# A change to a kernel

A Trainium2 kernel in Tile for eight cores. Each change is traced through the code before it is run; then its result is given, and at the end why.

## The inputs

From the reference program:

~~~python
kernel_name = 'mk_sandwich_d1_jaxref_r4_d23767'
_drawn_inputs = setup_float32
def setup_float32(seed: int=0):
    np.random.seed(seed)
    _w = jnp.asarray
    def _L0_attn_setup():
        import jax, jax.numpy as jnp
        import numpy as np
        def log_g(x):
            return jnp.where(x >= 0, jnp.log(jax.nn.relu(x) + 0.5), -jax.nn.softplus(-x))
        key = jax.random.key(0)
        k1, k2, k3 = jax.random.split(key, 3)
        B, S, D = (4, 1024, 512)
        D_INNER = int(D * 1.5)
        x = jax.random.normal(k1, (B, S, D), dtype=jnp.float32)
        w_hg = jax.random.normal(k2, (D, 2 * D_INNER), dtype=jnp.float32) * D ** (-0.5)
        w_out = jax.random.normal(k3, (D_INNER, D), dtype=jnp.float32) * D_INNER ** (-0.5)
        return {'x': x, 'w_hg': w_hg, 'w_out': w_out}
    _L0_attn_in = _L0_attn_setup()
    def _L0_ffn_setup():
        import jax, jax.numpy as jnp
        import numpy as np
        NUM_EXPERTS = 8
        TOP_K = 2
        EMB = 512
        MLP = 1024
        B, S = (4, 256)
        key = jax.random.key(0)
        ks = jax.random.split(key, 5)
        scale_x = 1.0
        return {'x': jax.random.normal(ks[0], (B, S, EMB), dtype=jnp.float32), 'gate_kernel': jax.random.normal(ks[1], (EMB, NUM_EXPERTS), dtype=jnp.float32) / np.sqrt(EMB), 'w0_kernel': jax.random.normal(ks[2], (NUM_EXPERTS, EMB, MLP), dtype=jnp.float32) / np.sqrt(EMB), 'w1_kernel': jax.random.normal(ks[3], (NUM_EXPERTS, EMB, MLP), dtype=jnp.float32) / np.sqrt(EMB), 'wo_kernel': jax.random.normal(ks[4], (NUM_EXPERTS, MLP, EMB), dtype=jnp.float32) / np.sqrt(MLP)}
    _L0_ffn_in = _L0_ffn_setup()
    _d = {'L0_attn_x': _L0_attn_in['x'], 'L0_attn_w_hg': _L0_attn_in['w_hg'], 'L0_attn_w_out': _L0_attn_in['w_out'], 'L0_ffn_gate_kernel': _L0_ffn_in['gate_kernel'], 'L0_ffn_w0_kernel': _L0_ffn_in['w0_kernel'], 'L0_ffn_w1_kernel': _L0_ffn_in['w1_kernel'], 'L0_ffn_wo_kernel': _L0_ffn_in['wo_kernel']}
    _x0 = _d['L0_attn_x']
    _d['L0_attn_x'] = jax.random.normal(jax.random.fold_in(jax.random.key(0), 1), (2, 1024, 512), dtype=_x0.dtype)
    del _x0
    return _d
def setup_float32(seed=0):
    import zlib
    import numpy as np
    out = dict(_drawn_inputs(seed))
    spreads = {}
    factors = {}
    for name, (base, spread) in spreads.items():
        noise = np.random.default_rng([zlib.crc32(name.encode()), seed]).standard_normal(out[name].shape)
        drawn = base * np.exp(spread * noise) if base else spread * noise
        out[name] = jnp.asarray(drawn.astype(out[name].dtype))
    for name, factor in factors.items():
        out[name] = (out[name] * factor).astype(out[name].dtype)
    return out
def setup_inputs():
    return {k: jnp.asarray(v).astype(jnp.bfloat16) for k, v in setup_float32(0).items()}
~~~

## The kernel

This version passes the check below.

~~~python
import numpy as np
from concourse import dve_ops, mybir
import concourse.bass as bass
from concourse.libnrt import PhysicalAddress, get_dma_mask_from_physical, logical_to_physical_core_id
BF = mybir.dt.bfloat16
F16 = mybir.dt.float16
F32 = mybir.dt.float32
I32 = mybir.dt.int32
U32 = mybir.dt.uint32
ALU = mybir.AluOpType
ACT = mybir.ActivationFunctionType
ET = mybir.EngineType
RG = [list(range(8))]
EPS = 1e-5
DEPTH = 4
NE = 4
W = 512
BIG = 3.38e38
YW = 1024 + W
def input_shard_spec():
    return {
        "L0_attn_x": ("core_a", ("core_b", "hbm"), None),
        "L0_ffn_w0_kernel": ("hbm", None, None),
        "L0_ffn_w1_kernel": ("hbm", None, None),
        "L0_ffn_wo_kernel": ("hbm", None, None),
    }
def kernel(tc, ins, outs):
    nc = tc.nc
    pe = nc.tensor
    x_in = ins["L0_attn_x"]
    whg_in = ins["L0_attn_w_hg"]
    wout_in = ins["L0_attn_w_out"]
    g_in = ins["L0_ffn_gate_kernel"]
    w0_in, w1_in, wo_in = ins["L0_ffn_w0_kernel"], ins["L0_ffn_w1_kernel"], ins["L0_ffn_wo_kernel"]
    out = outs[0]
    ctab = np.zeros((8, 20), np.float32)
    for c in range(8):
        for s in range(8):
            m = 1.0 if (s // 4 == c // 4 and s % 4 < c % 4) else 0.0
            ctab[c, s] = m
            ctab[c, 8 + s] = 1.0 - m
        ctab[c, 16:20] = NE * (c % 2) + np.arange(NE)
    ctab_t = nc.inline_tensor(ctab, name="ctab")
    sb_cm = tc.sbuf_pool(name="sb", bufs=1)
    sb = sb_cm.__enter__()
    at_cm = tc.sbuf_pool(name="at", bufs=1)
    ps_cm = tc.psum_pool(name="ps", bufs=1)
    ps = ps_cm.__enter__()
    at = at_cm.__enter__()
    chain = []
    def load(dst, src):
        d = nc.sync.dma_start(out=dst, in_=src)
        if len(chain) >= DEPTH:
            tc.add_manual_dep(d.ins, chain[-DEPTH].ins.name, mybir.DependencyInfo(mybir.DependencyClass.Sync, mybir.DependencyReason.DATA), reason="pace")
        chain.append(d)
    x_sb = sb.tile([128, 2, 512], BF, name="x_sb")
    nc.sync.dma_start(out=x_sb[:, 0], in_=x_in[0, 0:128])
    nc.scalar.dma_start(out=x_sb[:, 1], in_=x_in[0, 128:256])
    whg = at.tile([128, 4, 1536], BF, name="whg")
    whg_v = whg_in.rearrange("(k p) e -> p k e", p=128)
    for lo in (0, 384):
        nc.sync.dma_start(out=whg[:, :, lo:lo + 384], in_=whg_v[:, :, lo:lo + 384])
        nc.sync.dma_start(out=whg[:, :, 768 + lo:1152 + lo], in_=whg_v[:, :, 768 + lo:1152 + lo])
    wout = at.tile([128, 6, 512], BF, name="wout")
    nc.sync.dma_start(out=wout[:], in_=wout_in.rearrange("(k p) d -> p k d", p=128))
    gk = sb.tile([128, 4, 8], BF, name="gk")
    nc.sync.dma_start(out=gk[:], in_=g_in.rearrange("(k p) e -> p k e", p=128))
    pid = nc.sync.partition_id()
    cm = sb.tile([128, 20], F32, name="cm")
    nc.sync.dma_start(out=cm[:], in_=ctab_t[bass.ds(pid, 1), :].to_broadcast([128, 20]))
    wts, walls = [], []
    for e in range(NE):
        wall = sb.tile([128, 24, 512], BF, name=f"wall_{e}")
        walls.append(wall)
        w0 = wall[:, 0:8].rearrange("p (k a) m -> p k (a m)", a=2)
        w1 = wall[:, 8:16].rearrange("p (k a) m -> p k (a m)", a=2)
        wo = wall[:, 16:24]
        for dst, srcw in ((w0, w0_in[e]), (w1, w1_in[e]), (wo, wo_in[e])):
            n = dst.shape[1]
            sv = srcw.rearrange("(k p) m -> p k m", p=128)
            for q in range(4):
                load(dst[:, q * n // 4:(q + 1) * n // 4], sv[:, q * n // 4:(q + 1) * n // 4])
        wts.append((w0, w1, wo))
    hb = [ps.tile([128, 512], F32, name=f"hb{i}") for i in range(4)]
    yb = [ps.tile([128, 512], F32, name=f"yb{i}") for i in range(2)]
    G = ps.tile([128, 512], F32, name="G")
    CP = ps.tile([128, 512], F32, name="CP")
    H0 = CP[:].bitcast(F16)[:, 0:512].rearrange("p (a b) -> p a b", a=4)
    H = [H0, yb[1][:].bitcast(F16)[:, 0:512].rearrange("p (a b) -> p a b", a=4)]
    zb = sb.tile([128, 512], BF, name="zb")
    nc.vector.memset(zb[:], 0.0)
    def warm(n, rhs):
        for _ in range(n):
            pe.matmul(hb[3][:, 0:rhs.shape[1]], zb[:, 0:128], rhs, start=True, stop=True, skip_group_check=True)
    pe.matmul(G[:], zb[:, 0:128], zb[:], start=True, stop=True, skip_group_check=True)
    warm(8, zb[:])
    tiny = sb.tile([128, 1], F32, name="tiny")
    nc.vector.memset(tiny[:], 0.0)
    nc.scalar.activation(tiny[:], tiny[:], ACT.Sigmoid)
    nhalf = sb.tile([128, 1], F32, name="nhalf")
    nc.vector.memset(nhalf[:], -0.5)
    ebase = sb.tile([128, 4], F32, name="ebase")
    nc.vector.memset(ebase[:], float(np.e))
    mone = sb.tile([128, 4], F32, name="mone")
    nc.vector.memset(mone[:], -1.0)
    zeros = sb.tile([128, 256], F32, name="zeros")
    nc.vector.memset(zeros[:], 0.0)
    onesf = sb.tile([128, 9], F32, name="onesf")
    nc.vector.memset(onesf[:], 1.0)
    ones16 = sb.tile([128, 128], F16, name="ones16")
    nc.gpsimd.memset(ones16[:], 1.0)
    id16 = sb.tile([128, 128], F16, name="id16")
    nc.gpsimd.affine_select(out=id16[:], in_=ones16[:], pattern=[[-1, 128]], compare_op=ALU.is_equal, fill=0.0, base=0, channel_multiplier=1)
    ones = sb.tile([128, 128], BF, name="ones")
    nc.gpsimd.memset(ones[:], 1.0)
    tri = sb.tile([128, 128], BF, name="tri")
    nc.gpsimd.affine_select(out=tri[:], in_=ones[:], pattern=[[1, 128]], compare_op=ALU.is_gt, fill=0.0, base=0, channel_multiplier=-1)
    idb = sb.tile([128, 128], BF, name="idb")
    nc.gpsimd.affine_select(out=idb[:], in_=ones[:], pattern=[[-1, 128]], compare_op=ALU.is_equal, fill=0.0, base=0, channel_multiplier=1)
    def rstd(mv, nm):
        rs = sb.tile([128, 1], F32, name=f"rs_{nm}")
        ve = sb.tile([128, 1], F32, name=f"ve_{nm}")
        nc.vector.tensor_scalar(out=ve[:], in0=mv[:, 1:2], scalar1=EPS, scalar2=None, op0=ALU.add)
        nc.gpsimd.tensor_tensor(out=rs[:], in0=ve[:], in1=nhalf[:], op=ALU.pow)
        return rs
    def stats(srcap, nm):
        st = sb.tile([128, 6], F32, name=f"st_{nm}")
        mv = sb.tile([128, 2], F32, name=f"mv_{nm}")
        nc.vector.bn_stats(st[:], srcap)
        nc.vector.bn_aggr(mv[:], st[:])
        return mv, rstd(mv, nm)
    x1s = sb.tile([128, 2, 512], F32, name="x1s")
    x2n = sb.tile([128, 2, 512], F16, name="x2n")
    xpe = sb.tile([128, 2, 512], F16, name="xpe")
    ypo = sb.tile([128, 2, 512], BF, name="ypo")
    ype = sb.tile([128, 2, 512], BF, name="ype")
    xo = sb.tile([128, 2, 512], BF, name="xo")
    every = walls[0][:, 0:16].rearrange("p (r t) d -> p r t d", t=2)
    recv = sb.tile([48, 256], F16, name="recv")
    shift = sb.tile([128, 2], F32, name="shift")
    posm = sb.tile([128, 4, NE], F32, name="posm")
    w12 = sb.tile([128, 4, 2], F32, name="w12")
    slot = sb.tile([128, 4, 2], F32, name="slot")
    cnt_i = sb.tile([1, 16], I32, name="cnt_i")
    off_i = sb.tile([1, 8], I32, name="off_i")
    yp = sb.tile([128, 4, YW], BF, name="yp")
    yp3 = walls[1][:, 16:20]
    mkz = sb.tile([128, 8, NE], BF, name="mkz")
    nc.vector.memset(mkz[:], 0.0)
    sA = sb.tile([128, 6, 9], F32, name="sA")
    sH = sb.tile([128, 6, 9], F32, name="sH")
    nc.vector.memset(sA[:], 0.0)
    nc.vector.memset(sH[:], 0.0)
    def to_pair(cc, dst, srcap, sem):
        for arm in tc.SwitchCoreId([ET.Pool], n=128):
            pa = PhysicalAddress.from_phys(arm.pa.phys ^ 1)
            cc.remote_dma(dst, srcap, remote_sem=sem, pid=pa.pnc, routing_id=pa.rid, dma_engine_mask=0xFFFF)
        cc.wait_inc(sem, 16, acquire=[dst])
    cc_cm = tc.collective(replica_groups=RG, shared_outs=[recv[:], xpe[:]], sems=3)
    cc = cc_cm.__enter__()
    xnT = at.tile([128, 4, 256], F16, name="xnT")
    for t in range(2):
        mv, rs = stats(x_sb[:, t], f"x{t}")
        xn = sb.tile([128, 512], F16, name=f"xn{t}")
        nc.vector.tensor_scalar(out=xn[:], in0=x_sb[:, t], scalar1=mv[:, 0:1], scalar2=rs[:], op0=ALU.subtract, op1=ALU.mult)
        for k in range(4):
            pe.transpose(H[t][:, k], xn[:, k * 128:(k + 1) * 128], id16[:])
        (nc.scalar.copy if t == 0 else nc.vector.tensor_copy)(xnT[:, :, t * 128:(t + 1) * 128], H[t])
    hl = at.tile([128, 6, 256], F16, name="hl")
    Ac = at.tile([128, 6, 256], F16, name="Ac")
    with tc.sbuf_pool(name="sc", bufs=3) as sc:
        A_, S_, V_ = {}, {}, {}
        def scanA(j):
            nc.vector.tensor_tensor_scan(out=Ac[:, j], data0=A_[j][:], data1=zeros[:], initial=1.0, op0=ALU.mult, op1=ALU.add)
        def scanH(j):
            nc.vector.tensor_tensor_scan(out=hl[:, j], data0=A_[j][:], data1=V_[j][:], initial=0.0, op0=ALU.mult, op1=ALU.add)
        def gv(j):
            hg, sg, g = S_[j]
            if j in VEC:
                nc.vector.scalar_tensor_tensor(out=g[:], in0=hg[:, 0], scalar=0.5, in1=sg[:, 0], op0=ALU.add, op1=ALU.max)
            v = sc.tile([128, 256], F32, name="v")
            nc.gpsimd.tensor_tensor(out=v[:], in0=g[:], in1=sg[:, 1], op=ALU.mult)
            V_[j] = v
        VEC = (0, 4, 5)
        order = {0: ["A0", "g0"], 1: ["A1", "h0"], 2: ["A2", "h1"], 3: ["A3", "h2"], 4: ["g4", "A4"], 5: ["g5", "h3", "A5", "h4", "h5"]}
        with tc.manual_schedule(engines={ET.DVE}):
            for j in range(6):
                hg = hb[j % 4][:].rearrange("p (s c) -> p s c", s=2)
                for s in range(2):
                    for k in range(4):
                        pe.matmul(hg[:, s], whg[:, k, s * 768 + j * 128:s * 768 + (j + 1) * 128], xnT[:, k], start=(k == 0), stop=(k == 3), skip_group_check=True)
                a = sc.tile([128, 256], F32, name="a", bufs=6)
                nc.scalar.activation(a[:], hg[:, 1], ACT.Sigmoid, scale=-1.0)
                A_[j] = a
                sg = sc.tile([128, 2, 256], F32, name="sg")
                g = sc.tile([128, 256], F32, name="g")
                S_[j] = (hg, sg, g)
                if j not in VEC:
                    rl = sc.tile([128, 256], F32, name="rl")
                    ng = sc.tile([128, 256], F32, name="ng")
                    nc.scalar.activation(ng[:], hg[:, 0], ACT.Relu, scale=-1.0)
                    nc.scalar.activation(rl[:], hg[:, 0], ACT.Relu)
                    nc.scalar.activation(sg[:, 1], hg[:, 1], ACT.Sigmoid)
                    nc.scalar.activation(sg[:, 0], ng[:], ACT.Sigmoid, scale=-1.0)
                    nc.gpsimd.tensor_tensor(out=g[:], in0=rl[:], in1=sg[:, 0], op=ALU.add)
                    gv(j)
                else:
                    last_a = nc.scalar.activation(sg[:], hg, ACT.Sigmoid)
                for op in order[j]:
                    {"A": scanA, "h": scanH, "g": gv}[op[0]](int(op[1]))
    pe.transpose(H0[0:6, 0], Ac[:, :, 255], id16[:])
    pe.transpose(H0[0:6, 1], hl[:, :, 255], id16[:])
    endsT = sb.tile([6, 256], F16, name="endsT")
    ecp = nc.vector.tensor_copy(endsT[:], H0[0:6, 0:2].rearrange("p a b -> p (a b)"))
    warm(12, hl[:, 5])
    inc = cc.remote_dma_broadcast_einops(recv[:], endsT[:], remote_sem=cc.sems[0], repeat="R p f -> S (R p) f")
    cc.wait_inc(cc.sems[0], inc, acquire=[recv[:]])
    def later(ins_):
        tc.add_manual_dep(ins_.ins, ecp.ins.name, mybir.DependencyInfo(mybir.DependencyClass.Sync, mybir.DependencyReason.DATA), reason="idle time")
    iota1 = sb.tile([128, 512], F16, name="iota1")
    later(nc.gpsimd.iota(iota1[:], pattern=[[1, 512]], base=1, channel_multiplier=0, allow_small_or_imprecise_dtypes=True))
    iota10 = sb.tile([128, 1024], F16, name="iota10")
    later(nc.gpsimd.iota(iota10[:], pattern=[[1, 1024]], base=1, channel_multiplier=0, allow_small_or_imprecise_dtypes=True))
    sp = nc.scalar.activation(tiny[:], tiny[:], ACT.Silu)
    tc.add_manual_dep(sp.ins, last_a.ins.name, mybir.DependencyInfo(mybir.DependencyClass.Sync, mybir.DependencyReason.DATA), reason="table")
    yz = nc.scalar.copy(yp[:].rearrange("p d (a b) -> p (d a) b", b=512), zb[:].unsqueeze(1).to_broadcast([128, 12, 512]))
    tc.add_manual_dep(yz.ins, last_a.ins.name, mybir.DependencyInfo(mybir.DependencyClass.Sync, mybir.DependencyReason.DATA), reason="idle time")
    for t in range(2):
        for j in range(6):
            pe.matmul(yb[t][:], hl[:, j, t * 128:(t + 1) * 128], wout[:, j], start=(j == 0), stop=False, skip_group_check=True)
    for i in range(2):
        pe.transpose(H0[:, i, 0:48], recv[:, i * 128:(i + 1) * 128], id16[0:48, 0:48])
    for _ in range(6):
        pe.matmul(hb[3][:], recv[:, 0:128], zb[0:48, :], start=True, stop=True, skip_group_check=True)
    rv = [H0[:, i, 0:48].rearrange("p (r i) -> p i r", r=8) for i in range(2)]
    cm_m = cm[:, 0:8].unsqueeze(1).to_broadcast([128, 6, 8])
    cm_n = cm[:, 8:16].unsqueeze(1).to_broadcast([128, 6, 8])
    nc.vector.tensor_tensor(out=sA[:, :, 1:9], in0=rv[0], in1=cm_n, op=ALU.max)
    nc.vector.tensor_tensor(out=sH[:, :, 1:9], in0=rv[1], in1=cm_m, op=ALU.mult)
    hin = sb.tile([128, 6, 9], F32, name="hin")
    nc.vector.tensor_tensor_scan(out=hin[:].rearrange("p a b -> p (a b)"), data0=sA[:].rearrange("p a b -> p (a b)"), data1=sH[:].rearrange("p a b -> p (a b)"), initial=0.0, op0=ALU.mult, op1=ALU.add)
    Ah = at.tile([128, 6, 256], F16, name="Ah")
    for j in range(6):
        if True:
            nc.vector.tensor_scalar(out=Ah[:, j], in0=Ac[:, j], scalar1=hin[:, j, 8:9], scalar2=None, op0=ALU.mult)
    for t in range(2):
        for j in range(6):
            pe.matmul(yb[t][:], Ah[:, j, t * 128:(t + 1) * 128], wout[:, j], start=False, stop=(j == 5), skip_group_check=True)
    warm(14, Ah[:, 5])
    x2T = at.tile([128, 4, 4, 128], F16, name="x2T")
    lps = [hb[0][:, 0:8], hb[1][:, 0:8], hb[2][:, 0:8], G[:, 0:8]]
    def logits(t, srcap, eng):
        for k in range(4):
            pe.transpose(H[t % 2][:, k], srcap[:, k * 128:(k + 1) * 128], id16[:])
        eng(x2T[:, t], H[t % 2])
        for k in range(4):
            pe.matmul(lps[t], x2T[:, t, k], gk[:, k], start=(k == 0), stop=(k == 3), skip_group_check=True)
    def bn(t, srcap, nm):
        st = sb.tile([128, 6], F32, name=f"st_{nm}{t}")
        nc.vector.bn_stats(st[:], srcap)
        return st
    def ag(t, st, nm):
        mv = sb.tile([128, 2], F32, name=f"mv_{nm}{t}")
        nc.vector.bn_aggr(mv[:], st[:])
        return mv, rstd(mv, f"{nm}{t}")
    def resid(t, rs):
        nc.vector.scalar_tensor_tensor(out=x1s[:, t], in0=yb[t][:], scalar=rs[:], in1=x_sb[:, t], op0=ALU.mult, op1=ALU.add)
    def norm(t, mv2, rs2):
        nc.vector.tensor_scalar(out=x2n[:, t], in0=x1s[:, t], scalar1=mv2[:, 0:1], scalar2=rs2[:], op0=ALU.subtract, op1=ALU.mult)
    with tc.manual_schedule(engines={ET.DVE, ET.Pool}):
        h0 = ag(0, bn(0, yb[0][:], "o"), "o")
        h1 = ag(1, bn(1, yb[1][:], "o"), "o")
        resid(0, h0[1])
        y0 = bn(0, x1s[:, 0], "y")
        resid(1, h1[1])
        y0 = ag(0, y0, "y")
        y1 = ag(1, bn(1, x1s[:, 1], "y"), "y")
        norm(0, *y0)
        norm(1, *y1)
    to_pair(cc, xpe[:, 0], x2n[:, 0], cc.sems[1])
    to_pair(cc, xpe[:, 1], x2n[:, 1], cc.sems[2])
    for t, hh in ((0, h0), (1, h1)):
        nc.gpsimd.tensor_tensor(out=shift[:, t:t + 1], in0=hh[0][:, 0:1], in1=hh[1][:], op=ALU.mult)
    for t in range(2):
        logits(t, x2n[:, t], nc.scalar.copy)
    logits(2, xpe[:, 0], nc.scalar.copy)
    warm(8, x2n[:, 1, 0:256])
    logits(3, xpe[:, 1], nc.vector.tensor_copy)
    for _ in range(4):
        pe.matmul(hb[3][:], x2T[:, 3, 3], zb[:], start=True, stop=True, skip_group_check=True)
    mx = sb.tile([128, 4, 8], F32, name="mx")
    ix = sb.tile([128, 4, 8], U32, name="ix")
    with tc.manual_schedule(engines={ET.DVE}):
        for t in range(3):
            nc.vector.max(mx[:, t], lps[t])
        for t in range(3):
            nc.vector.max_index(ix[:, t], mx[:, t], lps[t])
        nc.vector.max(mx[:, 3], lps[3])
        nc.vector.max_index(ix[:, 3], mx[:, 3], lps[3])
    dd = sb.tile([128, 4], F32, name="dd")
    nc.gpsimd.tensor_tensor(out=dd[:], in0=mx[:, :, 1], in1=mx[:, :, 0], op=ALU.subtract)
    nc.gpsimd.tensor_tensor(out=dd[:], in0=ebase[:], in1=dd[:], op=ALU.pow)
    den = sb.tile([128, 4], F32, name="den")
    nc.gpsimd.tensor_scalar(out=den[:], in0=dd[:], scalar1=1.0, scalar2=None, op0=ALU.add)
    nc.gpsimd.tensor_tensor(out=w12[:, :, 0], in0=den[:], in1=mone[:], op=ALU.pow)
    nc.gpsimd.tensor_tensor(out=w12[:, :, 1], in0=dd[:], in1=w12[:, :, 0], op=ALU.mult)
    mjj = sb.tile([128, 4, 2, NE], BF, name="mjj")
    nc.vector.tensor_tensor(out=mjj[:], in0=cm[:, 16:20].unsqueeze(1).unsqueeze(1).to_broadcast([128, 4, 2, NE]), in1=ix[:, :, 0:2].unsqueeze(3).to_broadcast([128, 4, 2, NE]), op=ALU.is_equal)
    mk = mkz[:, 4:8]
    nc.vector.tensor_tensor(out=mk, in0=mjj[:, :, 0], in1=mjj[:, :, 1], op=ALU.add)
    rp = G[:, 32:52].rearrange("p (t e) -> p t e", t=5)
    for s_ in range(1, 5):
        pe.matmul(rp, ones[:], mkz[:, 4 - s_:9 - s_], start=(s_ == 1), stop=False, skip_group_check=True)
    pe.matmul(rp[:, 0:4], tri[:], mk, start=False, stop=True, skip_group_check=True)
    for _ in range(4):
        pe.matmul(hb[3][0:32, :], mkz[:].rearrange("p a b -> p (a b)"), zb[:], start=True, stop=True, skip_group_check=True)
    nc.vector.scalar_tensor_tensor(out=posm[:], in0=rp[:, 0:4], scalar=1.0, in1=mk, op0=ALU.add, op1=ALU.mult)
    nc.vector.tensor_scalar(out=cnt_i[:, 0:4], in0=rp[0:1, 4], scalar1=1.0, scalar2=None, op0=ALU.max)
    rsb = sb.tile([128, 5, NE], F32, name="rsb")
    nc.vector.tensor_copy(rsb[:], rp)
    xt = [x2n[:, 0], x2n[:, 1], xpe[:, 0], xpe[:, 1]]
    cc_cm.__exit__(None, None, None)
    at_cm.__exit__(None, None, None)
    ff_cm = tc.sbuf_pool(name="ff", bufs=2)
    ff = ff_cm.__enter__()
    srs = {}
    def shapes(eng, first, cols, n, top, nm):
        regs = [eng.alloc_register(f"{nm}{i}") for i in range(n)]
        eng.load(regs, cnt_i[0:1, cols:cols + n])
        for i in range(n):
            c = eng.snap(regs[i], min_val=1, max_val=top)
            sr = eng.shape_register(first + i)
            eng.move_shape([sr], [[(1, c), (1, 1), (1, 1), (1, 1)]])
            srs[eng, first + i] = sr
    def dyn(eng, i, ap):
        return ap.shape_from_register(srs[eng, i])
    shapes(pe, 0, 0, 1, W, "cntp")
    shapes(nc.scalar, 0, 0, 4, W, "cnta")
    gb = [yb[0], yb[1], G, CP]
    lb = hb + [G]
    lbn = [0]
    def onehots(e):
        P = [ff.tile([128, W], BF, name=f"P{t}") for t in range(4)]
        for t in range(4):
            o, i = P[t][:], iota1[:]
            if e in (1, 2):
                o, i = dyn(nc.vector, e, o), dyn(nc.vector, e, i)
            nc.vector.tensor_scalar(out=o, in0=i, scalar1=posm[:, t, e:e + 1], scalar2=None, op0=ALU.is_equal)
        return P
    def gather(e, P, d, xg):
        z = gb[d if e == 0 else d % 2]
        for t in range(4):
            pe.matmul(dyn(pe, e, z[:]), xt[t][:, d * 128:(d + 1) * 128], dyn(pe, e, P[t][:]), start=(t == 0), stop=(t == 3), skip_group_check=True)
        if e == 0 or d % 2 == 0:
            nc.scalar.activation(dyn(nc.scalar, e, xg[:, d]), dyn(nc.scalar, e, z[:]), ACT.Copy)
        else:
            nc.vector.tensor_copy(dyn(nc.vector, e, xg[:, d]), dyn(nc.vector, e, z[:]))
    muls = []
    def L1(e, xg, fill):
        w0, w1, _ = wts[e]
        hT = ff.tile([128, 8, W], BF, name="hT")
        for m in range(8):
            h = [lb[lbn[0] % 5], lb[(lbn[0] + 1) % 5]]
            lbn[0] += 2
            for s, wt in ((0, w0), (1, w1)):
                for k in range(4):
                    pe.matmul(dyn(pe, e, h[s][:]), wt[:, k, m * 128:(m + 1) * 128], dyn(pe, e, xg[:, k]), start=(k == 0), stop=(k == 3), skip_group_check=True)
            sl_ = ff.tile([128, W], BF, name="sl", bufs=3)
            nc.scalar.activation(dyn(nc.scalar, e, sl_[:]), dyn(nc.scalar, e, h[0][:]), ACT.Silu)
            mul = nc.vector.custom_op(dve_ops.TENSOR_MUL_SAT, out=dyn(nc.vector, e, hT[:, m]), in0=dyn(nc.vector, e, sl_[:]), in1=dyn(nc.vector, e, h[1][:]), s0=BIG, s1=-BIG)
            muls.append(mul)
            for f in fill.get(m, ()):
                f()
        return hT
    def L2(e, hT, d):
        wo = wts[e][2]
        z = yb[d % 2] if e < 3 or d < 2 else hb[d - 2]
        dst = yp[:, d, bass.ds(offs[d % 2][e], W)] if e < 3 else yp3[:, d]
        for k in range(8):
            pe.matmul(dyn(pe, e, z[:]), wo[:, k, d * 128:(d + 1) * 128], dyn(pe, e, hT[:, k]), start=(k == 0), stop=(k == 7), skip_group_check=True)
        (nc.scalar.copy if d % 2 == 0 else nc.vector.tensor_copy)(dst, z[:])
    P0 = onehots(0)
    shapes(nc.vector, 0, 0, 4, W, "cntv")
    xgs = [ff.tile([128, 4, W], BF, name="xg", bufs=4) for _ in range(4)]
    for d in range(4):
        gather(0, P0, d, xgs[0])
    incl = sb.tile([128, 5], F32, name="incl")
    nc.vector.memset(incl[:, 0:1], 0.0)
    nc.vector.tensor_tensor_scan(out=incl[:, 1:5], data0=onesf[:, 0:4], data1=rsb[:, 4], initial=0.0, op0=ALU.mult, op1=ALU.add)
    nc.vector.tensor_copy(off_i[:, 0:4], incl[0:1, 0:4])
    cut = sb.tile([1, 2, 4], F32, name="cut")
    nc.gpsimd.iota(cut[:], pattern=[[-512, 2], [128, 4]], base=512, channel_multiplier=0, allow_small_or_imprecise_dtypes=True)
    tot = sb.tile([1, 2], F32, name="tot")
    nc.vector.tensor_copy(tot[:, 0:1], incl[0:1, 3:4])
    nc.vector.tensor_copy(tot[:, 1:2], rsb[0:1, 4, 3:4])
    fl = sb.tile([1, 2, 4], F32, name="fl")
    nc.vector.tensor_tensor(out=fl[:], in0=tot[:].unsqueeze(2).to_broadcast([1, 2, 4]), in1=cut[:], op=ALU.is_gt)
    for g_ in range(2):
        nc.vector.tensor_scalar(out=cnt_i[:, 4 + 2 * g_:6 + 2 * g_], in0=fl[:, g_, g_:g_ + 2], scalar1=511.0, scalar2=1.0, op0=ALU.mult, op1=ALU.add)
        nc.vector.tensor_scalar(out=cnt_i[:, 10 + 2 * g_:12 + 2 * g_], in0=fl[:, g_, g_:g_ + 2], scalar1=127.0, scalar2=1.0, op0=ALU.mult, op1=ALU.add)
    fs = sb.tile([1, 2], F32, name="fs")
    nc.vector.reduce_sum(fs[:].unsqueeze(2), fl[:], axis=mybir.AxisListType.X)
    nc.vector.tensor_scalar(out=cnt_i[:, 8:10], in0=fs[:], scalar1=128.0, scalar2=1.0, op0=ALU.mult, op1=ALU.max)
    gs = sb.tile([128, 4, NE], F32, name="gs")
    nc.vector.scalar_tensor_tensor(out=gs[:], in0=rsb[:, 0:4], scalar=1.0, in1=incl[:, 0:4].unsqueeze(1).to_broadcast([128, 4, NE]), op0=ALU.add, op1=ALU.add)
    gm = sb.tile([128, 4, 2, NE], F32, name="gm")
    nc.vector.tensor_tensor(out=gm[:], in0=gs[:].unsqueeze(2).to_broadcast([128, 4, 2, NE]), in1=mjj[:], op=ALU.mult)
    nc.vector.reduce_sum(slot[:].unsqueeze(3), gm[:, :, :, 0:3], axis=mybir.AxisListType.X)
    offs = []
    for nm, eng in (("a", nc.scalar), ("v", nc.vector)):
        rg = [eng.alloc_register(f"off{nm}{e}") for e in range(4)]
        eng.load(rg, off_i[0:1, 0:4])
        offs.append([eng.snap(r, min_val=0, max_val=1024) for r in rg])
    C = ff.tile([128, 4, 8, 128], F16, name="C", bufs=1)
    C3 = walls[1][:, 20:24].bitcast(F16).rearrange("p t (a b) -> p t a b", a=4)
    w3 = ff.tile([128, 4, 2], F32, name="w3", bufs=1)
    diag = ff.tile([128, 4, 128], F16, name="diag", bufs=1)
    pas = []
    def diags():
        nc.gpsimd.tensor_tensor(out=w3[:], in0=w12[:], in1=mjj[:, :, :, 3], op=ALU.mult)
        nc.gpsimd.tensor_tensor(out=w3[:, :, 0], in0=w3[:, :, 0], in1=w3[:, :, 1], op=ALU.add)
        for t in range(4):
            nc.gpsimd.tensor_scalar(out=diag[:, t], in0=idb[:], scalar1=w3[:, t, 0:1], scalar2=None, op0=ALU.mult)
    def ctrans3(t, P):
        for q in range(4):
            o, i = CP[:, q * 128:(q + 1) * 128], diag[:, t]
            pe.matmul(o, P[t][:, q * 128:(q + 1) * 128], i, start=True, stop=True, skip_group_check=True)
        nc.scalar.copy(C3[:, t].rearrange("p a b -> p (a b)"), CP[:])
    def cmat(t):
        pa = ff.tile([128, 1024], F16, name="pa", bufs=4)
        pb = ff.tile([128, 1024], F16, name="pb", bufs=2)
        for j, q in enumerate((pa, pb)):
            ci = nc.vector.tensor_scalar(out=q[:], in0=iota10[:], scalar1=slot[:, t, j:j + 1], scalar2=w12[:, t, j:j + 1], op0=ALU.is_equal, op1=ALU.mult)
            tc.add_manual_dep(ci.ins, muls[-1].ins.name, mybir.DependencyInfo(mybir.DependencyClass.Sync, mybir.DependencyReason.DATA), reason="order")
        nc.gpsimd.tensor_tensor(out=pa[:], in0=pa[:], in1=pb[:], op=ALU.add)
        pas.append(pa)
    def ctrans(t, hf):
        for q in range(4):
            sl = hf * 4 + q
            o, i = CP[:, q * 128:(q + 1) * 128], idb[:]
            if hf:
                o, i = dyn(pe, 8 + (sl > 4), o), dyn(pe, 8 + (sl > 4), i)
            pe.matmul(o, pas[t][:, sl * 128:(sl + 1) * 128], i, start=True, stop=True, skip_group_check=True)
        if hf == 0:
            nc.scalar.copy(C[:, t, 0:4], CP[:].rearrange("p (a b) -> p a b", a=4))
        else:
            nc.scalar.activation(dyn(nc.scalar, 8, C[:, t, 4:8].rearrange("p a b -> p (a b)")), dyn(nc.scalar, 8, CP[:]), ACT.Copy)
    hts = []
    for e in range(4):
        if e == 0:
            shapes(pe, 1, 1, 3, W, "cntq")
        fill = {m: [] for m in range(8)}
        if e < 3:
            Pn = onehots(e + 1)
            for d in range(4):
                fill[d].append(lambda e=e, d=d, Pn=Pn: gather(e + 1, Pn, d, xgs[e + 1]))
        if e > 0:
            for d in range(4):
                fill[4 + d].append(lambda e=e, d=d: L2(e - 1, hts[e - 1], d))
        if e == 1:
            nc.gpsimd.memset(C[:, :, 4:8], 0.0)
            diags()
        if e == 2:
            shapes(pe, 4, 4, 4, 512, "wid")
            shapes(pe, 8, 10, 4, 128, "widp")
            shapes(nc.scalar, 4, 4, 5, 512, "wida")
        if e in (1, 2):
            fill[1].append(lambda e=e: cmat(2 * e - 2))
            fill[5].append(lambda e=e: cmat(2 * e - 1))
        if e > 1:
            for m in range(4):
                fill[2 * m].append(lambda e=e, m=m: ctrans(2 * (e - 2) + m // 2, m % 2))
        if e == 2:
            P3 = Pn
        if e == 3:
            for t in range(4):
                fill[2 * t + 1].append(lambda t=t: ctrans3(t, P3))
        hts.append(L1(e, xgs[e], fill))
    c2_cm = tc.collective(replica_groups=RG, shared_outs=[ype[:], walls[0][:]], sems=10)
    c2 = c2_cm.__enter__()
    ysl, ysl3 = walls[1][:, 0:8], walls[1][:, 8:12]
    acc = [z[:] for z in hb]
    def opt(sl, own):
        if own:
            return None if sl == 0 else 2 + (sl > 1)
        return None if sl < 4 else int(sl > 4)
    def ytrans(sl, own, z):
        r_, src_, dst_ = opt(sl, own), (yp3 if own else yp), (ysl3 if own else ysl)
        for d in range(4):
            o, i = z[:, d * 128:(d + 1) * 128], idb[:]
            if r_ is not None:
                o, i = dyn(pe, 8 + r_, o), dyn(pe, 8 + r_, i)
            pe.matmul(o, src_[:, d, sl * 128:(sl + 1) * 128], i, start=True, stop=True, skip_group_check=True)
        if r_ is None:
            (nc.scalar.copy if sl % 2 == 0 else nc.vector.tensor_copy)(dst_[:, sl], z[:])
        else:
            nc.scalar.activation(dyn(nc.scalar, 4 + r_, dst_[:, sl]), dyn(nc.scalar, 4 + r_, z[:]), ACT.Copy)
    def combine(t, own):
        for sl in range(4 if own else 8):
            r_ = opt(sl, own)
            o, r = acc[t], (ysl3 if own else ysl)[:, sl]
            if r_ is not None:
                o, r = dyn(pe, 4 + r_, o), dyn(pe, 4 + r_, r)
            pe.matmul(o, (C3 if own else C)[:, t, sl], r, start=(sl == 0 and not own), stop=False, skip_group_check=True)
    with tc.manual_schedule(engines={ET.PE}):
        for sl in range(8):
            ytrans(sl, False, (CP, G)[sl % 2])
        for d in range(4):
            L2(3, hts[3], d)
        combine(2, False)
        combine(3, False)
        for sl in range(4):
            ytrans(sl, True, yb[sl % 2])
        combine(2, True)
        combine(3, True)
        for t in (0, 1):
            combine(t, False)
            combine(t, True)
    nc.scalar.copy(ypo[:, 0], acc[2])
    nc.scalar.copy(ypo[:, 1], acc[3])
    for t in range(2):
        to_pair(c2, ype[:, t], ypo[:, t], c2.sems[t])
    ov = out.rearrange("b (q t p) d -> p (b q) t d", t=2, p=128)
    for t in range(2):
        pe.matmul(acc[t], idb[:], ype[:, t], start=False, stop=True, skip_group_check=True)
    with tc.manual_schedule(engines={ET.DVE}):
        fs_, nbs, x2s = [], [], []
        def fnb(t):
            nb = sb.tile([128, 1], F32, name=f"nb{t}")
            nc.vector.scalar_tensor_tensor(out=nb[:], in0=fs_[t][0][:, 0:1], scalar=fs_[t][1][:], in1=shift[:, t:t + 1], op0=ALU.mult, op1=ALU.add)
            nbs.append(nb)
        def fx2(t):
            x2 = ff.tile([128, 512], F32, name="x2")
            nc.vector.scalar_tensor_tensor(out=x2[:], in0=acc[t], scalar=fs_[t][1][:], in1=x1s[:, t], op0=ALU.mult, op1=ALU.add)
            x2s.append(x2)
        def fxo(t):
            nc.vector.tensor_scalar(out=xo[:, t], in0=x2s[t][:], scalar1=nbs[t][:], scalar2=None, op0=ALU.subtract)
        fs_.append(ag(0, bn(0, acc[0], "f"), "f"))
        fs_.append(ag(1, bn(1, acc[1], "f"), "f"))
        fnb(0)
        fx2(0)
        fnb(1)
        fxo(0)
        fx2(1)
        fxo(1)
    for t in range(2):
        for arm in tc.SwitchCoreId([ET.Pool, ET.SP, ET.Activation], n=512):
            lgc = arm.logical
            r = lgc % 8
            par = arm.pa.node_id & 1
            phys = [logical_to_physical_core_id(lgc - r + q, par, trn_type="TRN2") for q in range(8)]
            bits = [bin(get_dma_mask_from_physical(phys[q], phys[0])).count("1") for q in range(1, 8)]
            if r:
                pa_ = PhysicalAddress.from_phys(phys[0], node_id=arm.pa.node_id)
                c2.remote_dma(every[:, r, t], xo[:, t], remote_sem=c2.sems[2 + 4 * t + r // 2], pid=pa_.pnc, routing_id=pa_.rid, dma_engine_mask=get_dma_mask_from_physical(arm.pa.phys, phys[0]))
            else:
                nc.sync.dma_start(out=ov[:, 0, t], in_=xo[:, t])
                for q in range(4):
                    lo = max(2 * q, 1)
                    c2.wait_inc(c2.sems[2 + 4 * t + q], sum(bits[lo - 1:2 * q + 1]), acquire=[every[:, lo:2 * q + 2, t]])
                    (nc.sync if q < 2 else nc.scalar).dma_start(out=ov[:, lo:2 * q + 2, t], in_=every[:, lo:2 * q + 2, t])
    c2_cm.__exit__(None, None, None)
    ff_cm.__exit__(None, None, None)
    ps_cm.__exit__(None, None, None)
    sb_cm.__exit__(None, None, None)
~~~

## The check

Each version is built for the chip and then run in the instruction-level simulator with its race detector on. The run must end, and the outputs must be finite and agree with the reference within bounds. A version can fail by a data race, a semaphore race, a deadlock, NaN or inf, wrong values, a read of memory that it has not written, or a refusal by the build. The simulator fills memory that was never written with NaN and refuses most reads of bytes that still belong to an earlier tile. Tile gives a tile its slot at its first write; tiles of one tag take their slots in the order in which the code first writes them, while other ready work may be reordered; a deadlock over slots is found when the kernel is built.

## Change 1, to the kernel above

~~~diff
--- before.py
+++ after.py
@@ -16,7 +16,7 @@
 NE = 4
 W = 512
 BIG = 3.38e38
-YW = 1024 + W
+YW = 768
 def input_shard_spec():
     return {
         "L0_attn_x": ("core_a", ("core_b", "hbm"), None),
@@ -142,9 +142,8 @@
     w12 = sb.tile([128, 4, 2], F32, name="w12")
     slot = sb.tile([128, 4, 2], F32, name="slot")
     cnt_i = sb.tile([1, 16], I32, name="cnt_i")
-    off_i = sb.tile([1, 8], I32, name="off_i")
-    yp = sb.tile([128, 4, YW], BF, name="yp")
-    yp3 = walls[1][:, 16:20]
+    off_i = sb.tile([1, 16], I32, name="off_i")
+    yp = sb.tile([128, 2, 4, YW], BF, name="yp")
     mkz = sb.tile([128, 8, NE], BF, name="mkz")
     nc.vector.memset(mkz[:], 0.0)
     sA = sb.tile([128, 6, 9], F32, name="sA")
@@ -219,11 +218,9 @@
         tc.add_manual_dep(ins_.ins, ecp.ins.name, mybir.DependencyInfo(mybir.DependencyClass.Sync, mybir.DependencyReason.DATA), reason="idle time")
     iota1 = sb.tile([128, 512], F16, name="iota1")
     later(nc.gpsimd.iota(iota1[:], pattern=[[1, 512]], base=1, channel_multiplier=0, allow_small_or_imprecise_dtypes=True))
-    iota10 = sb.tile([128, 1024], F16, name="iota10")
-    later(nc.gpsimd.iota(iota10[:], pattern=[[1, 1024]], base=1, channel_multiplier=0, allow_small_or_imprecise_dtypes=True))
     sp = nc.scalar.activation(tiny[:], tiny[:], ACT.Silu)
     tc.add_manual_dep(sp.ins, last_a.ins.name, mybir.DependencyInfo(mybir.DependencyClass.Sync, mybir.DependencyReason.DATA), reason="table")
-    yz = nc.scalar.copy(yp[:].rearrange("p d (a b) -> p (d a) b", b=512), zb[:].unsqueeze(1).to_broadcast([128, 12, 512]))
+    yz = nc.scalar.copy(yp[:].rearrange("p h d s -> p (h d s)").rearrange("p (a b) -> p a b", b=512), zb[:].unsqueeze(1).to_broadcast([128, 12, 512]))
     tc.add_manual_dep(yz.ins, last_a.ins.name, mybir.DependencyInfo(mybir.DependencyClass.Sync, mybir.DependencyReason.DATA), reason="idle time")
     for t in range(2):
         for j in range(6):
@@ -286,7 +283,7 @@
     logits(2, xpe[:, 0], nc.scalar.copy)
     warm(8, x2n[:, 1, 0:256])
     logits(3, xpe[:, 1], nc.vector.tensor_copy)
-    for _ in range(4):
+    for _ in range(1):
         pe.matmul(hb[3][:], x2T[:, 3, 3], zb[:], start=True, stop=True, skip_group_check=True)
     mx = sb.tile([128, 4, 8], F32, name="mx")
     ix = sb.tile([128, 4, 8], U32, name="ix")
@@ -308,15 +305,17 @@
     nc.vector.tensor_tensor(out=mjj[:], in0=cm[:, 16:20].unsqueeze(1).unsqueeze(1).to_broadcast([128, 4, 2, NE]), in1=ix[:, :, 0:2].unsqueeze(3).to_broadcast([128, 4, 2, NE]), op=ALU.is_equal)
     mk = mkz[:, 4:8]
     nc.vector.tensor_tensor(out=mk, in0=mjj[:, :, 0], in1=mjj[:, :, 1], op=ALU.add)
-    rp = G[:, 32:52].rearrange("p (t e) -> p t e", t=5)
+    rp = G[:, 32:56].rearrange("p (t e) -> p t e", t=6)
     for s_ in range(1, 5):
-        pe.matmul(rp, ones[:], mkz[:, 4 - s_:9 - s_], start=(s_ == 1), stop=False, skip_group_check=True)
+        pe.matmul(rp[:, 0:5], ones[:], mkz[:, 4 - s_:9 - s_], start=(s_ == 1), stop=False, skip_group_check=True)
     pe.matmul(rp[:, 0:4], tri[:], mk, start=False, stop=True, skip_group_check=True)
-    for _ in range(4):
+    for i in range(2):
+        pe.matmul(rp[:, 5], ones[:], mk[:, i], start=(i == 0), stop=(i == 1), skip_group_check=True)
+    for _ in range(1):
         pe.matmul(hb[3][0:32, :], mkz[:].rearrange("p a b -> p (a b)"), zb[:], start=True, stop=True, skip_group_check=True)
     nc.vector.scalar_tensor_tensor(out=posm[:], in0=rp[:, 0:4], scalar=1.0, in1=mk, op0=ALU.add, op1=ALU.mult)
     nc.vector.tensor_scalar(out=cnt_i[:, 0:4], in0=rp[0:1, 4], scalar1=1.0, scalar2=None, op0=ALU.max)
-    rsb = sb.tile([128, 5, NE], F32, name="rsb")
+    rsb = sb.tile([128, 6, NE], F32, name="rsb")
     nc.vector.tensor_copy(rsb[:], rp)
     xt = [x2n[:, 0], x2n[:, 1], xpe[:, 0], xpe[:, 1]]
     cc_cm.__exit__(None, None, None)
@@ -337,16 +336,15 @@
     shapes(pe, 0, 0, 1, W, "cntp")
     shapes(nc.scalar, 0, 0, 4, W, "cnta")
     gb = [yb[0], yb[1], G, CP]
-    lb = hb + [G]
+    lb = hb + [G, CP]
     lbn = [0]
-    def onehots(e):
-        P = [ff.tile([128, W], BF, name=f"P{t}") for t in range(4)]
-        for t in range(4):
-            o, i = P[t][:], iota1[:]
-            if e in (1, 2):
-                o, i = dyn(nc.vector, e, o), dyn(nc.vector, e, i)
-            nc.vector.tensor_scalar(out=o, in0=i, scalar1=posm[:, t, e:e + 1], scalar2=None, op0=ALU.is_equal)
-        return P
+    def onehot(e, t, P):
+        o, i = P[t][:], iota1[:]
+        if e > 0:
+            o, i = dyn(nc.vector, e, o), dyn(nc.vector, e, i)
+        nc.vector.tensor_scalar(out=o, in0=i, scalar1=posm[:, t, e:e + 1], scalar2=None, op0=ALU.is_equal)
+    def onehots():
+        return [ff.tile([128, W], BF, name=f"P{t}") for t in range(4)]
     def gather(e, P, d, xg):
         z = gb[d if e == 0 else d % 2]
         for t in range(4):
@@ -360,7 +358,7 @@
         w0, w1, _ = wts[e]
         hT = ff.tile([128, 8, W], BF, name="hT")
         for m in range(8):
-            h = [lb[lbn[0] % 5], lb[(lbn[0] + 1) % 5]]
+            h = [lb[lbn[0] % 6], lb[(lbn[0] + 1) % 6]]
             lbn[0] += 2
             for s, wt in ((0, w0), (1, w1)):
                 for k in range(4):
@@ -374,148 +372,110 @@
         return hT
     def L2(e, hT, d):
         wo = wts[e][2]
-        z = yb[d % 2] if e < 3 or d < 2 else hb[d - 2]
-        dst = yp[:, d, bass.ds(offs[d % 2][e], W)] if e < 3 else yp3[:, d]
+        z = yb[d % 2] if e < 3 or d < 2 else (G, CP)[d - 2]
         for k in range(8):
             pe.matmul(dyn(pe, e, z[:]), wo[:, k, d * 128:(d + 1) * 128], dyn(pe, e, hT[:, k]), start=(k == 0), stop=(k == 7), skip_group_check=True)
-        (nc.scalar.copy if d % 2 == 0 else nc.vector.tensor_copy)(dst, z[:])
-    P0 = onehots(0)
+        nc.vector.tensor_copy(yp[:, 1, d, bass.ds(offv[e], 256)], z[:, bass.ds(offv[4 + e], 256)])
+        nc.scalar.copy(yp[:, 0, d, bass.ds(offa[e], 256)], z[:, 0:256])
+    P0 = onehots()
+    for t in range(4):
+        onehot(0, t, P0)
     shapes(nc.vector, 0, 0, 4, W, "cntv")
     xgs = [ff.tile([128, 4, W], BF, name="xg", bufs=4) for _ in range(4)]
     for d in range(4):
         gather(0, P0, d, xgs[0])
-    incl = sb.tile([128, 5], F32, name="incl")
-    nc.vector.memset(incl[:, 0:1], 0.0)
-    nc.vector.tensor_tensor_scan(out=incl[:, 1:5], data0=onesf[:, 0:4], data1=rsb[:, 4], initial=0.0, op0=ALU.mult, op1=ALU.add)
-    nc.vector.tensor_copy(off_i[:, 0:4], incl[0:1, 0:4])
-    cut = sb.tile([1, 2, 4], F32, name="cut")
-    nc.gpsimd.iota(cut[:], pattern=[[-512, 2], [128, 4]], base=512, channel_multiplier=0, allow_small_or_imprecise_dtypes=True)
-    tot = sb.tile([1, 2], F32, name="tot")
-    nc.vector.tensor_copy(tot[:, 0:1], incl[0:1, 3:4])
-    nc.vector.tensor_copy(tot[:, 1:2], rsb[0:1, 4, 3:4])
-    fl = sb.tile([1, 2, 4], F32, name="fl")
-    nc.vector.tensor_tensor(out=fl[:], in0=tot[:].unsqueeze(2).to_broadcast([1, 2, 4]), in1=cut[:], op=ALU.is_gt)
-    for g_ in range(2):
-        nc.vector.tensor_scalar(out=cnt_i[:, 4 + 2 * g_:6 + 2 * g_], in0=fl[:, g_, g_:g_ + 2], scalar1=511.0, scalar2=1.0, op0=ALU.mult, op1=ALU.add)
-        nc.vector.tensor_scalar(out=cnt_i[:, 10 + 2 * g_:12 + 2 * g_], in0=fl[:, g_, g_:g_ + 2], scalar1=127.0, scalar2=1.0, op0=ALU.mult, op1=ALU.add)
-    fs = sb.tile([1, 2], F32, name="fs")
-    nc.vector.reduce_sum(fs[:].unsqueeze(2), fl[:], axis=mybir.AxisListType.X)
-    nc.vector.tensor_scalar(out=cnt_i[:, 8:10], in0=fs[:], scalar1=128.0, scalar2=1.0, op0=ALU.mult, op1=ALU.max)
+    cx = sb.tile([128, 2, 5], F32, name="cx")
+    c0 = sb.tile([128, 2, 5], F32, name="c0")
+    nc.vector.memset(c0[:], 1.0)
+    nc.vector.memset(c0[:, :, 0:1], 0.0)
+    nc.vector.memset(cx[:], 0.0)
+    nc.vector.tensor_copy(cx[:, 0, 1:5], rsb[:, 5])
+    nc.vector.tensor_tensor(out=cx[:, 1, 1:5], in0=rsb[:, 4], in1=rsb[:, 5], op=ALU.subtract)
+    incl = sb.tile([128, 2, 5], F32, name="incl")
+    nc.vector.tensor_tensor_scan(out=incl[:].rearrange("p a b -> p (a b)"), data0=c0[:].rearrange("p a b -> p (a b)"), data1=cx[:].rearrange("p a b -> p (a b)"), initial=0.0, op0=ALU.mult, op1=ALU.add)
+    nc.vector.tensor_copy(off_i[:, 0:8].rearrange("p (a b) -> p a b", a=2), incl[0:1, :, 0:4])
+    nc.vector.tensor_copy(off_i[:, 8:12], rsb[0:1, 5])
+    fl = sb.tile([1, 2], F32, name="fl")
+    nc.vector.tensor_tensor(out=fl[:, 0:1], in0=incl[0:1, 0, 4:5], in1=incl[0:1, 1, 4:5], op=ALU.max)
+    nc.vector.tensor_scalar(out=fl[:, 1:2], in0=fl[:, 0:1], scalar1=384.0, scalar2=511.0, op0=ALU.is_gt, op1=ALU.mult)
+    nc.vector.tensor_scalar(out=cnt_i[:, 4:5], in0=fl[:, 1:2], scalar1=1.0, scalar2=None, op0=ALU.add)
     gs = sb.tile([128, 4, NE], F32, name="gs")
-    nc.vector.scalar_tensor_tensor(out=gs[:], in0=rsb[:, 0:4], scalar=1.0, in1=incl[:, 0:4].unsqueeze(1).to_broadcast([128, 4, NE]), op0=ALU.add, op1=ALU.add)
+    nc.vector.scalar_tensor_tensor(out=gs[:, 0:2], in0=rsb[:, 0:2], scalar=1.0, in1=incl[:, 0, 0:4].unsqueeze(1).to_broadcast([128, 2, NE]), op0=ALU.add, op1=ALU.add)
+    bB = sb.tile([128, NE], F32, name="bB")
+    nc.vector.tensor_tensor(out=bB[:], in0=incl[:, 1, 0:4], in1=rsb[:, 5], op=ALU.subtract)
+    nc.vector.scalar_tensor_tensor(out=gs[:, 2:4], in0=rsb[:, 2:4], scalar=1.0, in1=bB[:].unsqueeze(1).to_broadcast([128, 2, NE]), op0=ALU.add, op1=ALU.add)
     gm = sb.tile([128, 4, 2, NE], F32, name="gm")
     nc.vector.tensor_tensor(out=gm[:], in0=gs[:].unsqueeze(2).to_broadcast([128, 4, 2, NE]), in1=mjj[:], op=ALU.mult)
-    nc.vector.reduce_sum(slot[:].unsqueeze(3), gm[:, :, :, 0:3], axis=mybir.AxisListType.X)
-    offs = []
-    for nm, eng in (("a", nc.scalar), ("v", nc.vector)):
-        rg = [eng.alloc_register(f"off{nm}{e}") for e in range(4)]
-        eng.load(rg, off_i[0:1, 0:4])
-        offs.append([eng.snap(r, min_val=0, max_val=1024) for r in rg])
-    C = ff.tile([128, 4, 8, 128], F16, name="C", bufs=1)
-    C3 = walls[1][:, 20:24].bitcast(F16).rearrange("p t (a b) -> p t a b", a=4)
-    w3 = ff.tile([128, 4, 2], F32, name="w3", bufs=1)
-    diag = ff.tile([128, 4, 128], F16, name="diag", bufs=1)
+    nc.vector.reduce_sum(slot[:].unsqueeze(3), gm[:], axis=mybir.AxisListType.X)
+    def offsets(eng, cols, n, top, nm):
+        rg = [eng.alloc_register(f"{nm}{e}") for e in range(n)]
+        eng.load(rg, off_i[0:1, cols:cols + n])
+        return [eng.snap(r, min_val=0, max_val=top[i // 4]) for i, r in enumerate(rg)]
+    offa = offsets(nc.scalar, 0, 4, (512,), "offa")
+    offv = offsets(nc.vector, 4, 8, (512, 256), "offv")
+    C = ff.tile([128, 4, 4, 128], F16, name="C", bufs=1)
     pas = []
-    def diags():
-        nc.gpsimd.tensor_tensor(out=w3[:], in0=w12[:], in1=mjj[:, :, :, 3], op=ALU.mult)
-        nc.gpsimd.tensor_tensor(out=w3[:, :, 0], in0=w3[:, :, 0], in1=w3[:, :, 1], op=ALU.add)
-        for t in range(4):
-            nc.gpsimd.tensor_scalar(out=diag[:, t], in0=idb[:], scalar1=w3[:, t, 0:1], scalar2=None, op0=ALU.mult)
-    def ctrans3(t, P):
-        for q in range(4):
-            o, i = CP[:, q * 128:(q + 1) * 128], diag[:, t]
-            pe.matmul(o, P[t][:, q * 128:(q + 1) * 128], i, start=True, stop=True, skip_group_check=True)
-        nc.scalar.copy(C3[:, t].rearrange("p a b -> p (a b)"), CP[:])
     def cmat(t):
-        pa = ff.tile([128, 1024], F16, name="pa", bufs=4)
-        pb = ff.tile([128, 1024], F16, name="pb", bufs=2)
+        pa = ff.tile([128, 512], F16, name="pa", bufs=4)
+        pb = ff.tile([128, 512], F16, name="pb", bufs=4)
         for j, q in enumerate((pa, pb)):
-            ci = nc.vector.tensor_scalar(out=q[:], in0=iota10[:], scalar1=slot[:, t, j:j + 1], scalar2=w12[:, t, j:j + 1], op0=ALU.is_equal, op1=ALU.mult)
+            ci = nc.vector.tensor_scalar(out=q[:], in0=iota1[:], scalar1=slot[:, t, j:j + 1], scalar2=w12[:, t, j:j + 1], op0=ALU.is_equal, op1=ALU.mult)
             tc.add_manual_dep(ci.ins, muls[-1].ins.name, mybir.DependencyInfo(mybir.DependencyClass.Sync, mybir.DependencyReason.DATA), reason="order")
         nc.gpsimd.tensor_tensor(out=pa[:], in0=pa[:], in1=pb[:], op=ALU.add)
         pas.append(pa)
-    def ctrans(t, hf):
+    def ctrans(t):
+        z = yb[t % 2]
         for q in range(4):
-            sl = hf * 4 + q
-            o, i = CP[:, q * 128:(q + 1) * 128], idb[:]
-            if hf:
-                o, i = dyn(pe, 8 + (sl > 4), o), dyn(pe, 8 + (sl > 4), i)
-            pe.matmul(o, pas[t][:, sl * 128:(sl + 1) * 128], i, start=True, stop=True, skip_group_check=True)
-        if hf == 0:
-            nc.scalar.copy(C[:, t, 0:4], CP[:].rearrange("p (a b) -> p a b", a=4))
-        else:
-            nc.scalar.activation(dyn(nc.scalar, 8, C[:, t, 4:8].rearrange("p a b -> p (a b)")), dyn(nc.scalar, 8, CP[:]), ACT.Copy)
+            pe.matmul(z[:, q * 128:(q + 1) * 128], pas[t][:, q * 128:(q + 1) * 128], idb[:], start=True, stop=True, skip_group_check=True)
+        (nc.scalar.copy if t % 2 == 0 else nc.vector.tensor_copy)(C[:, t].rearrange("p a b -> p (a b)"), z[:])
     hts = []
     for e in range(4):
+        fill = {m: [] for m in range(8)}
         if e == 0:
-            shapes(pe, 1, 1, 3, W, "cntq")
-        fill = {m: [] for m in range(8)}
+            shapes(pe, 1, 1, 4, W, "cntq")
+        else:
+            for d in range(4):
+                fill[d].append(lambda e=e, d=d: L2(e - 1, hts[e - 1], d))
         if e < 3:
-            Pn = onehots(e + 1)
+            Pn = onehots()
+            for t in range(4):
+                fill[t // 2].append(lambda e=e, t=t, Pn=Pn: onehot(e + 1, t, Pn))
             for d in range(4):
-                fill[d].append(lambda e=e, d=d, Pn=Pn: gather(e + 1, Pn, d, xgs[e + 1]))
-        if e > 0:
-            for d in range(4):
-                fill[4 + d].append(lambda e=e, d=d: L2(e - 1, hts[e - 1], d))
-        if e == 1:
-            nc.gpsimd.memset(C[:, :, 4:8], 0.0)
-            diags()
-        if e == 2:
-            shapes(pe, 4, 4, 4, 512, "wid")
-            shapes(pe, 8, 10, 4, 128, "widp")
-            shapes(nc.scalar, 4, 4, 5, 512, "wida")
+                fill[3 + d].append(lambda e=e, d=d, Pn=Pn: gather(e + 1, Pn, d, xgs[e + 1]))
         if e in (1, 2):
-            fill[1].append(lambda e=e: cmat(2 * e - 2))
+            fill[4].append(lambda e=e: cmat(2 * e - 2))
             fill[5].append(lambda e=e: cmat(2 * e - 1))
         if e > 1:
-            for m in range(4):
-                fill[2 * m].append(lambda e=e, m=m: ctrans(2 * (e - 2) + m // 2, m % 2))
-        if e == 2:
-            P3 = Pn
-        if e == 3:
-            for t in range(4):
-                fill[2 * t + 1].append(lambda t=t: ctrans3(t, P3))
+            fill[5 if e == 3 else 2].append(lambda e=e: ctrans(2 * e - 4))
+            fill[6 if e == 3 else 3].append(lambda e=e: ctrans(2 * e - 3))
         hts.append(L1(e, xgs[e], fill))
     c2_cm = tc.collective(replica_groups=RG, shared_outs=[ype[:], walls[0][:]], sems=10)
     c2 = c2_cm.__enter__()
-    ysl, ysl3 = walls[1][:, 0:8], walls[1][:, 8:12]
+    ysl = walls[1][:, 0:8].rearrange("p (h s) d -> p h s d", h=2)
     acc = [z[:] for z in hb]
-    def opt(sl, own):
-        if own:
-            return None if sl == 0 else 2 + (sl > 1)
-        return None if sl < 4 else int(sl > 4)
-    def ytrans(sl, own, z):
-        r_, src_, dst_ = opt(sl, own), (yp3 if own else yp), (ysl3 if own else ysl)
+    def ytrans(h, sl, z):
         for d in range(4):
-            o, i = z[:, d * 128:(d + 1) * 128], idb[:]
-            if r_ is not None:
-                o, i = dyn(pe, 8 + r_, o), dyn(pe, 8 + r_, i)
-            pe.matmul(o, src_[:, d, sl * 128:(sl + 1) * 128], i, start=True, stop=True, skip_group_check=True)
-        if r_ is None:
-            (nc.scalar.copy if sl % 2 == 0 else nc.vector.tensor_copy)(dst_[:, sl], z[:])
-        else:
-            nc.scalar.activation(dyn(nc.scalar, 4 + r_, dst_[:, sl]), dyn(nc.scalar, 4 + r_, z[:]), ACT.Copy)
-    def combine(t, own):
-        for sl in range(4 if own else 8):
-            r_ = opt(sl, own)
-            o, r = acc[t], (ysl3 if own else ysl)[:, sl]
-            if r_ is not None:
-                o, r = dyn(pe, 4 + r_, o), dyn(pe, 4 + r_, r)
-            pe.matmul(o, (C3 if own else C)[:, t, sl], r, start=(sl == 0 and not own), stop=False, skip_group_check=True)
+            pe.matmul(z[:, d * 128:(d + 1) * 128], yp[:, h, d, sl * 128:(sl + 1) * 128], idb[:], start=True, stop=True, skip_group_check=True)
+        (nc.scalar.copy if sl % 2 == 0 else nc.vector.tensor_copy)(ysl[:, h, sl], z[:])
+    def combine(t):
+        for sl in range(4):
+            o, r = acc[t], ysl[:, t // 2, sl]
+            if sl == 3:
+                o, r = dyn(pe, 4, o), dyn(pe, 4, r)
+            pe.matmul(o, C[:, t, sl], r, start=(sl == 0), stop=False, skip_group_check=True)
     with tc.manual_schedule(engines={ET.PE}):
-        for sl in range(8):
-            ytrans(sl, False, (CP, G)[sl % 2])
         for d in range(4):
             L2(3, hts[3], d)
-        combine(2, False)
-        combine(3, False)
         for sl in range(4):
-            ytrans(sl, True, yb[sl % 2])
-        combine(2, True)
-        combine(3, True)
-        for t in (0, 1):
-            combine(t, False)
-            combine(t, True)
+            ytrans(1, sl, (hb[0], hb[1], yb[0], yb[1])[sl])
+        for sl in range(2):
+            ytrans(0, sl, (G, CP)[sl])
+        combine(2)
+        combine(3)
+        for sl in range(2, 4):
+            ytrans(0, sl, yb[sl % 2])
+        combine(0)
+        combine(1)
     nc.scalar.copy(ypo[:, 0], acc[2])
     nc.scalar.copy(ypo[:, 1], acc[3])
     for t in range(2):
~~~

### Trace

1. Hunks in order.
 - `YW` 1536 → 768. `yp` becomes [128, 2, 4, 768] BF (half, d, slot), `yp3` goes, `off_i` grows to 16.
 - `iota10` goes; `yz` clears `yp` through a flat view; two filler loops shrink.
 - `rp` becomes G[:, 32:56], a sixth row holds own-tile counts, and `rsb` has 6 rows.
 - `lb` gains CP (6 banks). `onehots` splits, and expert 3 gets dynamic widths.
 - `L2` uses G and CP for e=3, d=2,3, and evacuates two 256-wide windows, one at a register offset.
 - Offsets and `slot` are rebuilt per half. `C` shrinks to 4 slots; `pa`/`pb` become 512 wide.
 - `ctrans` moves from CP to yb; `ctrans3` and `diags` go; the fills move.
 - `ytrans`, `combine` and the final PE order are rewritten.

2. `yp` clear. 2·4·768 = 6144 = 12·512, so `"p (a b) -> p a b", b=512` gives 12 rows, equal to the source. Every byte of `yp` is written. Closed.

3. Does the second `start=True` in G damage the ranks? `rp[:, 0:5]` gets s_=1..4 and `tri` adds to `rp[:, 0:4]`, all before `pe.matmul(rp[:, 5], ones[:], mk[:, i], start=(i == 0)...)`. The Trainium skill on PSUM says such a start clears bits over the bank, not data, and matmuls complete in program order. All these matmuls wait on the same `mkz` write, and no accumulation into rows 0..4 follows. i=1 adds where i=0 set the bits. Row 5 is nA per expert over tiles 0 and 1. `rsb` copies six written rows. Closed.

4. Offsets. The scan has `c0[:, :, 0:1]` = 0, so each half restarts; `incl[:, 0, 0:4]` is the exclusive prefix of nA and `incl[:, 1, 0:4]` that of nB = total − nA. A half has 256 tokens with at most two local experts each, so its sum is ≤ 512. `offv` tops 512 and 256 give 512+256 = 768 = YW and 256+256 = 512 = a bank. Slots in half B are rank + 1 + offB − nA, which fits. `slot` ≤ 512 is within `iota1`. `cnt_i[:, 4:5]` is 512 or 1 and is written before `shapes(pe, 1, 1, 4, W, "cntq")`. Closed.

5. Pools and slots. `C` 4 KiB, `pa` 4 KiB, `pb` 4 KiB replace a larger total, so no growth matters. `P0..P3` keep two slots: expert e+1's tile is first written in L1(e), and the tile two back was read by an earlier gather. `hT` has two slots: L2(e−1) is issued at m=0..3 of L1(e), so the slot is free for L1(e+1). No cycle found.

6. Dynamic widths. `onehot` writes cnt[e] columns for e > 0 and `gather` reads `dyn(pe, e, P[t][:])`, the same count. `xg`, `h`, `sl_` and `hT` follow. `ctrans3`, which needed full `P`, is gone. Closed.

7. `L2` evacuation. The matmuls write `dyn(pe, e, z[:])`, cnt[e] columns only. Then come
 `nc.vector.tensor_copy(yp[:, 1, d, bass.ds(offv[e], 256)], z[:, bass.ds(offv[4 + e], 256)])` and `nc.scalar.copy(yp[:, 0, d, bass.ds(offa[e], 256)], z[:, 0:256])`.
 Both are full width, so columns past cnt[e] must hold finite old data. The DVE window is [nA, nA+256). For even routing nA = 256·2/8 = 64 and cnt = 128, giving window [64, 320).
 - yb0, yb1: written across 512 columns by the `wout` matmuls `pe.matmul(yb[t][:], ...)`. Safe.
 - G (e=3, d=2): written across 512 by the first `pe.matmul(G[:], zb[:, 0:128], zb[:], ...)`. Safe.
 - CP (e=3, d=3): who wrote columns 256..319?

8. Writers of CP before L2(3, ·, 3). `H0 = CP[:].bitcast(F16)[:, 0:512]` is 512 halves = 1024 bytes, so fp32 columns 0..255. All transposes into H0 (xn, ends, recv, logits for even t) stay there. `gather(0, ·, 3)` writes `dyn(pe, 0, z[:])`, cnt[0] columns. L1 takes pairs (hb0,hb1), (hb2,hb3), (G,CP), and CP is written as `dyn(pe, e, h[s][:])`, cnt[e] columns. The old `ctrans` and `ctrans3`, which filled all of CP, now use yb or are gone. `warm` writes hb[3] only. `ytrans(0, 1, CP)` does write all 512, but the manual PE order puts the four L2(3) calls first.
 So CP is written up to max(256, largest local count), while the read goes to nA[3]+256. Some local expert would need cnt ≥ 256 + nA[3].

9. Can the counts save it? A pair has 512 tokens, two of eight experts each: mean 128 per expert. Attention output may have a common component that skews routing, so a count above 256 is conceivable. It would have to reach about 320 in the local expert group of every one of the eight cores, both groups included. That is not to be expected, so on at least some cores CP columns from about 256 up were never written and hold NaN.

10. Where the NaN goes. With nA = 64 and offB[3] near 192, window entries 192..255 land in `yp[:, 1, 3, 384:448]`. Nothing writes there afterwards, since e=3 is last. `ytrans(1, 3, yb[1])` multiplies columns 384..511 by `idb`, so NaN reaches `yb[1][:, 384:512]` and `ysl[:, 1, 3]`. `combine` on sl=3 is one column wide when the half's total is ≤ 384, and that column is feature 0, from d=0; then the NaN stays in intermediates. Where the total exceeds 384 the width is 512, and where offB[3] − nA[3] < 128 the NaN lands in slot block 2, which `combine` reads in full; zero weight times NaN puts NaN into acc[2] or acc[3], then `ypo`, `ype` and the output. Either way NaN appears on the way.

11. Remaining places. `ytrans(1, 0..1)` borrows hb0 and hb1; `combine(0)` and `combine(1)` later start at sl=0 with full width. `ytrans(0, 0..1)` uses G and CP after L2(3) reads them, and Tile orders that on the tile. DVE and ACT both read z in one bank; Tile serializes a same-bank pair of engines. `ctrans` fills all four q of `C[:, t]`. The DVE copies have one PSUM input each, at fp32-aligned offsets. `sems=10` and the later waits are unchanged. No fault here.

12. Forecast. No build, slot or semaphore fault was found. The certain weakness is the DVE window on CP at e=3, d=3, reading columns that lost full-width writers when `ctrans` and `ctrans3` left CP. Never-written PSUM is NaN-filled, so the expected first symptom is NaN in `yp` and onward; a report as an unwritten read is the nearest alternative.

Verdict before the run: it produces NaN or inf (chance of passing: 6 in 100).

### Result

The version read memory that it had not written, or went out of bounds.

~~~text
concourse.bass_interp.WorkerFailure: Worker process crashed during simulation: 1 (exit code 1), 3 (exit code 1), 5 (exit code 1), 7 (exit code 1)
Worker 1 raised RuntimeError: Attempt to read data for psum tensor CP_178 (id: 8) accessed memory that's partially uninitialized
(The other workers' errors are in this exception's `raised`, and on stderr.)
~~~

## Trying a fix

Steps 7 to 9 found this fault. The message names `CP_178` on worker 1: the DVE window of `L2(3, ·, 3)` reads CP columns without a writer. A repair must write all 512 columns earlier; a startup matmul beside G's keeps the new bank rotation.

~~~diff
--- before.py
+++ after.py
@@ -94,4 +94,5 @@
             pe.matmul(hb[3][:, 0:rhs.shape[1]], zb[:, 0:128], rhs, start=True, stop=True, skip_group_check=True)
     pe.matmul(G[:], zb[:, 0:128], zb[:], start=True, stop=True, skip_group_check=True)
+    pe.matmul(CP[:], zb[:, 0:128], zb[:], start=True, stop=True, skip_group_check=True)
     warm(8, zb[:])
     tiny = sb.tile([128, 1], F32, name="tiny")
~~~

The added matmul writes finite zeros into every CP column before any other use of the bank, as its neighbour does for G. Later fp16 transposes leave finite bit patterns, and surplus window entries meet zero weights in `C`. No tile, slot or semaphore is added. The remaining risk is a second fault in the rebuilt offsets or the PE order that the early crash hid; the trace found none there. Chance of passing: 87 in 100.

The patched version passed the check.

The run confirms that the startup matmul beside G's cures the fault; the patched version was not run on a chip. It costs one more PE matmul and gives up no part of the change. "A repair must write all 512 columns earlier" is too strong: the transposes into `H0` already write columns 0 to 255, so a matmul over columns 256 to 511 would be enough, or `hb[d - 2]` as `z` for `d` of 2 and 3, as before the change, which no run tested.

## Why change 1 failed

The rule comes from the message: a PSUM read that touches never-written bytes is refused. A copy of fixed width at a register offset therefore needs earlier writers for every column that it reads, also for those past the width of its own matmuls.

Before the change, the last expert's `L2` used `hb[0]` and `hb[1]` for `d` of 2 and 3, whose 512 columns the `hg` matmuls write, and `ctrans` with `hf == 0` filled `CP` before copying it.

On a chip the read returns leftovers, which the Trainium skill's PSUM page says persist across kernels. Finite leftovers meet zero weights; only a NaN or inf would harm. Not run.

The trace in hindsight. The trace found the real cause, but its forecast named the wrong symptom first, so it was not right. Steps 7 and 8 decided it: the full-width window against `max(256, largest local count)`, which recounts correctly.

Step 12 is false in "the expected first symptom is NaN in `yp` and onward": the simulator refused the read of `CP` itself, which the step had named only as the nearest alternative, so no NaN reached `yp`. Step 10's "NaN appears on the way" is false for the same reason. Step 10 also ties the width of the `sl=3` matmul to one half's total, but `fl[:, 0:1]` takes the larger of the two halves, so one width serves both.

Step 9 rested on a guess about routing. The result settles it for worker 1; the errors of workers 3, 5 and 7 are not printed, and the even workers are not listed. Step 10's even-routing numbers stay unconfirmed. Step 11 named no second fault, and the patched version passed.

To carry over. When a change moves a fixed-width PSUM read with a register offset to another bank, or takes full-width writers away from that bank, compare the highest column read with the columns written by runtime-width matmuls and bitcast views. In this simulator a never-written PSUM column is refused at such a read, before any NaN spreads.
